# A change to a kernel

A Trainium2 kernel in Tile for eight cores. Each change is traced through the code before it is run; then its result is given, and at the end why.

## The inputs

From the reference program:

~~~python
kernel_name = 'mk_sandwich_d1_jaxref_r8_185eba'
~~~

The reference program's inputs, by name, type and shape, before any split over the cores:

~~~text
L0_attn_x: bfloat16 [8, 512, 128]
L0_attn_ln1_w: bfloat16 [128]
L0_attn_Wq: bfloat16 [128, 128]
L0_attn_Wk: bfloat16 [128, 128]
L0_attn_Wv: bfloat16 [128, 128]
L0_attn_rel_bias: bfloat16 [32, 16]
L0_attn_scale: bfloat16 [16]
L0_attn_Wo: bfloat16 [128, 128]
L0_attn_ln2_w: bfloat16 [128]
L0_attn_W1: bfloat16 [128, 512]
L0_attn_W2: bfloat16 [512, 128]
L0_ffn_router_w: bfloat16 [8, 128]
L0_ffn_gate_w: bfloat16 [8, 352, 128]
L0_ffn_up_w: bfloat16 [8, 352, 128]
L0_ffn_down_w: bfloat16 [8, 128, 352]
~~~

## The kernel

This version passes the check below.

~~~python
import math
from contextlib import ExitStack
import ml_dtypes
import numpy as np
from concourse import bass, mybir
from concourse.libnrt import (
    PhysicalAddress,
    get_dma_mask_from_physical,
    logical_to_physical_core_id,
)
BF = mybir.dt.bfloat16
F32 = mybir.dt.float32
AF = mybir.ActivationFunctionType
ALU = mybir.AluOpType
AX = mybir.AxisListType
ET = mybir.EngineType
CORES = ("core_a", "core_b", "hbm")
NSYNC = mybir.DependencyInfo(mybir.DependencyClass.NoSync, mybir.DependencyReason.DATA)
def input_shard_spec():
    return {
        "L0_attn_x": (CORES, None, None),
        "L0_ffn_gate_w": (CORES, None, None),
        "L0_ffn_up_w": (CORES, None, None),
        "L0_ffn_down_w": (CORES, None, None),
    }
def _bucket(d):
    if d < 16:
        return d
    return min(16 + int(np.float32(np.log(np.float32(d) / np.float32(16))) / np.float32(math.log(8.0)) * np.float32(16)), 31)
C_ID, C_BLK, C_SEL0, C_MASK = 0, 128, 256, 384
C_END = 388
def _consts():
    a = np.zeros((128, C_END), np.float32)
    p = np.arange(128)
    a[p, C_ID + p] = 1.0
    a[:, C_BLK:C_BLK + 128] = (p[:, None] // 8 == p[None, :] // 8)
    for c in range(4):
        a[:, C_MASK + c] = (p // 8) % 4 == c
    a[:, C_SEL0] = 1.0
    b = np.zeros((32, 256), np.float32)
    for i in range(256):
        b[_bucket(i + 1), i] += 1.0
        b[31, i] -= 1.0
    return [v.astype(ml_dtypes.bfloat16) for v in (a, b)]
def kernel(tc, ins, outs):
    nc = tc.nc
    x = ins["L0_attn_x"]
    out = outs[0]
    ca, cb = _consts()
    ca_d = nc.inline_tensor(ca, name="ca_d")
    cb_d = nc.inline_tensor(cb, name="cb_d")
    def raw(i):
        return i.ins if hasattr(i, "ins") else i
    def dep(frm, to):
        tc.add_manual_dep(raw(frm), raw(to).name, NSYNC, reason="order")
    es = ExitStack()
    with es:
        cp = es.enter_context(tc.sbuf_pool(name="cp", bufs=1))
        wk = es.enter_context(tc.sbuf_pool(name="wk", bufs=2))
        pp = es.enter_context(tc.sbuf_pool(name="pp", bufs=8))
        dr = es.enter_context(tc.tile_pool(name="dr", bufs=1, space=bass.MemoryType.DRAM))
        es2 = ExitStack()
        ps_m = es2.enter_context(tc.psum_pool(name="ps_m", bufs=3))
        ps_s = es2.enter_context(tc.psum_pool(name="ps_s", bufs=2))
        ps_y = es2.enter_context(tc.psum_pool(name="ps_y", bufs=1))
        misc = [ps_m]
        def mtile(shape, dt=F32):
            return misc[0].tile(shape, dt, name="mm", tag="m")
        mine = cp.tile([128, 1152], BF, name="mine")
        every = cp.tile([128, 8, 1152], BF, name="every")
        gb = [cp.tile([128, 8, 256], BF, name=f"gb{h}") for h in range(2)]
        tcc = es.enter_context(tc.collective(replica_groups=[list(range(8))], shared_outs=[every[:], gb[0][:], gb[1][:]], sems=3))
        nc.scalar.preload_act_table_set("natural_log_exp_and_others")
        xs = cp.tile([128, 4, 128], BF, name="xs")
        nc.sync.dma_start(out=xs[:].rearrange("p (h t) d -> p h (t d)", h=2), in_=x[0, :, :].rearrange("(h p t) d -> p h (t d)", h=2, t=2))
        sc32 = cp.tile([32, 16], BF, name="sc32")
        nc.scalar.dma_start(out=sc32[:], in_=ins["L0_attn_scale"][:].partition_broadcast(32))
        relb = cp.tile([32, 16], BF, name="relb")
        nc.scalar.dma_start(out=relb[:], in_=ins["L0_attn_rel_bias"][:, :])
        cst = cp.tile([128, C_END], BF, name="cst")
        nc.sync.dma_start(out=cst[:], in_=ca_d[:, :])
        oh = cp.tile([32, 256], BF, name="oh")
        nc.sync.dma_start(out=oh[:], in_=cb_d[:, :])
        wqkv = cp.tile([128, 3, 128], BF, name="wqkv")
        ln1 = cp.tile([128, 1], BF, name="ln1")
        sch = cp.tile([128, 1], BF, name="sch")
        nc.gpsimd.dma_start(out=ln1[:], in_=ins["L0_attn_ln1_w"][:].unsqueeze(1))
        nc.gpsimd.dma_start(out=wqkv[:, 0, :], in_=ins["L0_attn_Wq"][:, :])
        nc.gpsimd.dma_start(out=wqkv[:, 1, :], in_=ins["L0_attn_Wk"][:, :])
        nc.gpsimd.dma_start(out=sch[:], in_=ins["L0_attn_scale"][:].unsqueeze(1).broadcast_to([16, 8]))
        nc.gpsimd.dma_start(out=wqkv[:, 2, :], in_=ins["L0_attn_Wv"][:, :])
        ga = cp.tile([128, 3, 128], BF, name="ga")
        ua = cp.tile([128, 3, 128], BF, name="ua")
        da = cp.tile([128, 352], BF, name="da")
        wo = cp.tile([128, 128], BF, name="wo")
        w1 = cp.tile([128, 512], BF, name="w1")
        w2 = cp.tile([128, 4, 128], BF, name="w2")
        ln2 = cp.tile([128, 1], BF, name="ln2")
        rw = cp.tile([8, 128], BF, name="rw")
        fm = cp.tile([128, 8], F32, name="fm")
        eps6 = cp.tile([128, 1], F32, name="eps6")
        halfm = cp.tile([128, 2], F32, name="halfm")
        vx = cp.tile([128, 4, 16, 9], BF, name="vx")
        fsb = cp.tile([16, 384], BF, name="fsb")
        fdr = dr.tile([16, 384], BF, name="fdr")
        ee = cp.tile([128, 16, 256], BF, name="ee")
        qm = cp.tile([128, 2, 4, 256], BF, name="qm")
        rbs = cp.tile([32, 16], F32, name="rbs")
        rbh = cp.tile([32, 2, 16], BF, name="rbh")
        st = cp.tile([128, 4, 6], F32, name="st")
        mv = cp.tile([128, 4, 2], F32, name="mv")
        vv = cp.tile([128, 2, 4], F32, name="vv")
        rab = cp.tile([128, 2, 4], F32, name="rab")
        xn = cp.tile([128, 4, 128], BF, name="xn")
        xl = cp.tile([128, 4, 128], F32, name="xl")
        xlb = cp.tile([128, 4, 128], BF, name="xlb")
        xnT = cp.tile([128, 512], BF, name="xnT")
        xr = cp.tile([128, 512], BF, name="xr")
        qn = cp.tile([128, 512], BF, name="qn")
        kn = cp.tile([128, 512], BF, name="kn")
        ktm = cp.tile([128, 4, 512], BF, name="ktm")
        ident = cst[:, C_ID:C_ID + 128]
        blk1 = cst[:, C_BLK:C_BLK + 128]
        perm = lambda a: a.rearrange("b (j c) -> b c j", c=4)
        fap = fdr[:]
        def rev(kb, n):
            a = xnT[:]
            return bass.AP(a.tensor, a.offset + kb * 128 + 127, [list(a.ap[0]), [128, n], [-1, 128]])
        def bns(hf):
            for t in range(2):
                nc.vector.bn_stats(out=st[:, hf * 2 + t, :], in_=xs[:, hf * 2 + t, :])
        def stats(hf):
            bns(hf)
            stats2(hf)
        def stats2(hf):
            for t in range(2):
                nc.vector.bn_aggr(out=mv[:, hf * 2 + t, :], in_=st[:, hf * 2 + t, :])
            h2 = slice(hf * 2, hf * 2 + 2)
            nc.vector.tensor_scalar(out=vv[:, 0, h2], in0=mv[:, h2, 1], scalar1=1.0 + 1e-6, scalar2=1e-11, op0=ALU.mult, op1=ALU.add)
            nc.vector.tensor_scalar(out=vv[:, 1, h2], in0=mv[:, h2, 1], scalar1=1e-5, scalar2=None, op0=ALU.add)
            nc.scalar.activation(out=vv[:, :, h2], in_=vv[:, :, h2], func=AF.Ln)
            nc.scalar.activation(out=rab[:, :, h2], in_=vv[:, :, h2], func=AF.Exp, scale=-0.5)
        def normx(hf):
            for t in range(2):
                b = hf * 2 + t
                nc.vector.tensor_scalar(out=xn[:, b, :], in0=xs[:, b, :], scalar1=mv[:, b, 0:1], scalar2=rab[:, 0, b:b + 1], op0=ALU.subtract, op1=ALU.mult)
            xnp = mtile([128, 2, 128], BF)
            for t in range(2):
                nc.tensor.transpose(out=xnp[:, t, :], in_=xn[:, hf * 2 + t, :], identity=ident)
            return xnp
        def evacx(hf, xnp):
            hs = slice(hf * 256, hf * 256 + 256)
            nc.vector.tensor_scalar(out=xnT[:, hs].rearrange("p (q t) -> p t q", t=2), in0=xnp[:], scalar1=fm[:, 4:5], scalar2=None, op0=ALU.mult)
        def proj(hf):
            hs = slice(hf * 256, hf * 256 + 256)
            qk = mtile([128, 512])
            nc.tensor.matmul(out=qk[:, 0:256], lhsT=wqkv[:, 0, :], rhs=xnT[:, hs], start=True, stop=True)
            nc.tensor.matmul(out=qk[:, 256:512], lhsT=wqkv[:, 1, :], rhs=rev(hf * 2, 2), start=True, stop=True)
            sq = wk.tile([128, 512], BF, name="sq")
            nc.scalar.activation(out=sq[:], in_=qk[:], func=AF.Square)
            sm_ = ps_y.tile([128, 512], F32, name="qs", tag="yp")
            nc.tensor.matmul(out=sm_[:], lhsT=blk1, rhs=sq[:], start=True, stop=True)
            rr = wk.tile([128, 512], F32, name="rr")
            nc.scalar.activation(out=rr[:], in_=sm_[:], func=AF.Ln, bias=eps6[:])
            nc.scalar.activation(out=rr[:], in_=rr[:], func=AF.Exp, scale=-0.5)
            return qk, rr
        def qkn(hf, qk, rr, part=0):
            hs = slice(hf * 256, hf * 256 + 256)
            def ktmask(c):
                nc.vector.tensor_scalar(out=ktm[:, c, hs], in0=kn[:, hs], scalar1=fm[:, c:c + 1], scalar2=None, op0=ALU.mult)
            def knorm():
                nc.vector.tensor_tensor(out=kn[:, hs], in0=qk[:, 256:512], in1=rr[:, 256:512], op=ALU.mult)
            def qnorm():
                nc.vector.scalar_tensor_tensor(out=qn[:, hs], in0=qk[:, 0:256], scalar=fm[:, 6:7], in1=rr[:, 0:256], op0=ALU.mult, op1=ALU.mult)
                for j in range(4):
                    p4 = slice(32 * j, 32 * j + 32)
                    if hf == 0 and j >= 2:
                        nc.scalar.activation(out=qm[p4, hf, j, :], in_=qn[p4, hs], func=AF.Copy)
                    else:
                        nc.vector.tensor_copy(out=qm[p4, hf, j, :], in_=qn[p4, hs])
            if hf == 0:
                qnorm()
                knorm()
                for c in range(4):
                    ktmask(c)
            else:
                qnorm()
                yield
                knorm()
                yield
                for c in range(4):
                    ktmask(c)
                    if c % 2:
                        yield
            yield
        def vproj(hf):
            hs = slice(hf * 256, hf * 256 + 256)
            nc.vector.tensor_copy(out=xr[:, hs].rearrange("p (n k) -> p n k", n=2), in_=rev(hf * 2, 2))
            v_ps = mtile([128, 2, 128])
            for t in range(2):
                nc.tensor.matmul(out=v_ps[:, t, :], lhsT=xr[:, (hf * 2 + t) * 128:(hf * 2 + t + 1) * 128], rhs=wqkv[:, 2, :], start=True, stop=True)
            return v_ps
        def vevac(hf, v_ps):
            nc.vector.tensor_copy(out=vx[:, hf * 2:hf * 2 + 2, :, 0:8], in_=v_ps[:].rearrange("p k (h d) -> p k h d", h=16))
        ms_ = es.enter_context(tc.manual_schedule(engines={ET.DVE, ET.PE, ET.Activation}))
        if True:
            nc.vector.memset(eps6[:], 1e-6)
            nc.vector.memset(halfm[:], -0.5)
            nc.vector.memset(vx[:], 1.0)
            nc.vector.memset(fsb[:, 0:128], 0.0)
            nc.vector.memset(qm[:], 0.0)
            stats(0)
            nc.vector.tensor_tensor(out=rbs[:].rearrange("b (c j) -> b c j", c=4), in0=perm(relb[:]), in1=perm(sc32[:]), op=ALU.mult)
            nc.vector.tensor_copy(out=rbh[:, 0, :], in_=rbs[:])
            nc.vector.tensor_tensor(out=rbh[:, 1, :], in0=rbs[:], in1=rbh[:, 0, :], op=ALU.subtract)
            fps = mtile([16, 256])
            for i in range(2):
                nc.tensor.matmul(out=fps[:], lhsT=rbh[:, i, :], rhs=oh[:], start=i == 0, stop=i == 1)
            nc.scalar.activation(out=fsb[:, 128:384], in_=fps[:], func=AF.Exp)
            nc.sync.dma_start(out=fdr[:], in_=fsb[:])
            for c in range(4):
                src = bass.AP(fap.tensor, fap.offset + c * 4 * 384, [[1, 128], [384, 4], [1, 256]])
                nc.sync.dma_start(out=ee[:, c * 4:c * 4 + 4, :], in_=src)
            xnp0 = normx(0)
            nc.vector.tensor_copy(out=fm[:, 4:5], in_=ln1[:])
            bns(1)
            evacx(0, xnp0)
            stats2(1)
            qk0, rr0 = proj(0)
            nc.vector.tensor_copy(out=fm[:, 0:4], in_=cst[:, C_MASK:C_MASK + 4])
            nc.vector.tensor_copy(out=fm[:, 6:7], in_=sch[:])
            xnp1 = normx(1)
            v0 = vproj(0)
            evacx(1, xnp1)
            vevac(0, v0)
            list(qkn(0, qk0, rr0))
            qk1, rr1 = proj(1)
            v1 = vproj(1)
            vevac(1, v1)
        kv1 = qkn(1, qk1, rr1)
        nc.gpsimd.dma_start(out=wo[:], in_=ins["L0_attn_Wo"][:, :])
        nc.gpsimd.dma_start(out=w1[:], in_=ins["L0_attn_W1"][:, :])
        nc.gpsimd.dma_start(out=w2[:], in_=ins["L0_attn_W2"][:, :].rearrange("(c p) d -> p c d", p=128))
        nc.gpsimd.dma_start(out=ln2[:], in_=ins["L0_attn_ln2_w"][:].unsqueeze(1))
        for t, n in ((ga, "gate_w"), (ua, "up_w")):
            w = ins["L0_ffn_" + n]
            nc.gpsimd.dma_start(out=t[:, 0:2, :], in_=w[0, 0:256, :].rearrange("(c p) h -> p c h", p=128))
            nc.gpsimd.dma_start(out=t[0:96, 2, :], in_=w[0, 256:352, :])
        nc.gpsimd.dma_start(out=da[:], in_=ins["L0_ffn_down_w"][0, :, :])
        nc.gpsimd.dma_start(out=rw[:], in_=ins["L0_ffn_router_w"][:, :])
        for t in range(4):
            nc.gpsimd.tensor_scalar(out=xl[:, t, :], in0=xs[:, t, :], scalar1=mv[:, t, 0:1], scalar2=rab[:, 1, t:t + 1], op0=ALU.subtract, op1=ALU.mult)
        nc.gpsimd.tensor_copy(out=xlb[:], in_=xl[:])
        nc.gpsimd.memset(mine[:, 1024:1152], 0.0)
        nc.gpsimd.memset(mine[:, 352:384], 0.0)
        nc.gpsimd.memset(mine[:, 736:768], 0.0)
        x1 = cp.tile([128, 4, 128], F32, name="x1")
        rT = cp.tile([128, 8], BF, name="rT")
        last_exp = []
        def weights():
            for i, t in ((0, ga), (1, ua)):
                wp = mtile([128, 384], BF)
                for c in range(3):
                    n = 128 if c < 2 else 96
                    nc.tensor.transpose(out=wp[:, c * 128:c * 128 + n], in_=t[0:n, c, :], identity=ident[0:n, 0:n])
                nc.vector.tensor_copy(out=mine[:, i * 384:i * 384 + 352], in_=wp[:, 0:352])
                yield
            wp = mtile([128, 384], BF)
            for c in range(3):
                n = 128 if c < 2 else 96
                nc.tensor.transpose(out=wp[0:n, c * 128:c * 128 + 128], in_=da[:, c * 128:c * 128 + n], identity=ident)
            nc.vector.tensor_copy(out=mine[:, 768:1024], in_=wp[:, 0:256])
            nc.vector.tensor_copy(out=mine[0:96, 1024:1152], in_=wp[0:96, 256:384])
            inc = tcc.remote_dma_broadcast_einops(every[:], mine[:], remote_sem=tcc.sems[0], repeat="R p f -> S p R f")
            tcc.wait_inc(tcc.sems[0], inc, acquire=[every[:]])
            yield
            nc.vector.tensor_copy(out=fm[:, 5:6], in_=ln2[:])
            rtp = mtile([128, 8], BF)
            nc.tensor.transpose(out=rtp[:], in_=rw[:], identity=ident[0:8, 0:8])
            nc.vector.tensor_copy(out=rT[:], in_=rtp[:])
            yield
        def ln_stats(srcs, tag):
            n = len(srcs)
            s6 = wk.tile([128, 2, 6], F32, name="s6" + tag)
            m2 = wk.tile([128, 2, 2], F32, name="m2" + tag)
            ve = wk.tile([128, 2], F32, name="ve" + tag)
            rs = wk.tile([128, 2], F32, name="rs" + tag)
            for t in range(n):
                nc.vector.bn_stats(out=s6[:, t, :], in_=srcs[t])
            for t in range(n):
                nc.vector.bn_aggr(out=m2[:, t, :], in_=s6[:, t, :])
            nc.vector.tensor_scalar(out=ve[:, 0:n], in0=m2[:, 0:n, 1], scalar1=1e-5, scalar2=None, op0=ALU.add)
            nc.gpsimd.tensor_tensor(out=rs[:, 0:n], in0=ve[:, 0:n], in1=halfm[:, 0:n], op=ALU.pow)
            return m2, rs
        units = []
        for hf in range(2):
            if hf:
                for kb in range(2):
                    units += [(hf, kb, c) for c in range(4)]
            for c in (0, 2):
                units += [(hf, 2 * hf, c), (hf, 2 * hf, c + 1), (hf, 2 * hf + 1, c)]
        pts = {}
        sps = {}
        yps = {}
        first = {}
        def S(n):
            hf, kb, c = units[n]
            sp = ps_s.tile([128, 2, 512], F32, name="ss", tag="s")
            sps[n] = sp
            for i in range(2):
                if kb == 2 * hf + 1:
                    nc.tensor.matmul(out=sp[:, i, :], lhsT=ktm[:, c + i, kb * 128:(kb + 1) * 128], rhs=qm[:, hf, :, 128:256], start=True, stop=True)
                else:
                    nc.tensor.matmul(out=sp[:, i, :], lhsT=ktm[:, c, kb * 128:(kb + 1) * 128], rhs=qm[:, hf, 2 * i:2 * i + 2, :], start=True, stop=True)
        def EX(n):
            pt = pp.tile([128, 1024], BF, name="pt", tag="pt")
            pts[n] = pt
            last_exp[:] = [nc.scalar.activation(out=pt[:], in_=sps[n][:].rearrange("p a b -> p (a b)"), func=AF.Exp)]
        def EM(n):
            hf, kb, c = units[n]
            pt = pts[n]
            if kb == 2 * hf + 1:
                nc.vector.tensor_tensor(out=pt[:].rearrange("p (h q) -> p h q", h=8), in0=pt[:].rearrange("p (h q) -> p h q", h=8), in1=ee[:, c * 4:c * 4 + 8, 0:128], op=ALU.mult)
            elif kb == 2 * hf:
                nc.vector.tensor_tensor(out=pt[:].rearrange("p (h q) -> p h q", h=4), in0=pt[:].rearrange("p (h q) -> p h q", h=4), in1=ee[:, c * 4:c * 4 + 4, :], op=ALU.mult)
            elif kb == 1:
                p3 = pt[:].rearrange("p (h q) -> p h q", h=4)[:, :, 0:128]
                nc.vector.tensor_tensor(out=p3, in0=p3, in1=ee[:, c * 4:c * 4 + 4, 128:256], op=ALU.mult)
        def acc_mm(hf, o, l, r):
            mm = nc.tensor.matmul(out=o, lhsT=l, rhs=r, start=hf not in first, stop=False, skip_group_check=True)
            if hf not in first:
                first[hf] = mm
            else:
                dep(mm, first[hf])
        def PV(n):
            hf, kb, c = units[n]
            if hf not in yps:
                yps[hf] = ps_y.tile([128, 2, 16, 9], F32, name="yp", tag="yp")
            for i in range(8):
                if kb == 2 * hf + 1:
                    b, h = 1, 4 * (i % 4) + c + i // 4
                else:
                    b, h = i % 2, 4 * (i // 2) + c
                acc_mm(hf, yps[hf][:, b, h, :], pts[n][:, i * 128:(i + 1) * 128], vx[:, kb, h, :])
            if n == 5:
                for kb in range(4):
                    acc_mm(0, yps[0][:, 0, :, :].rearrange("p h d -> p (h d)"), cst[:, C_SEL0:C_SEL0 + 128], vx[:, kb, :, :].rearrange("p h d -> p (h d)"))
        xhTs, lgs, mxs, dgs = {}, {}, {}, {}
        def post(hf):
            yp = yps[hf]
            b2 = slice(hf * 2, hf * 2 + 2)
            rd = wk.tile([128, 2, 16], F32, name="rd")
            nc.vector.reciprocal(out=rd[:], in_=yp[:, :, :, 8])
            yy = wk.tile([128, 2, 16, 8], BF, name="yy")
            nc.vector.tensor_tensor(out=yy[:], in0=yp[:, :, :, 0:8], in1=rd[:].unsqueeze(3).broadcast_to([128, 2, 16, 8]), op=ALU.mult)
            yield
            yt_ps = mtile([128, 256], BF)
            for t in range(2):
                nc.tensor.transpose(out=yt_ps[:, t * 128:(t + 1) * 128], in_=yy[:, t, :, :].rearrange("p h d -> p (h d)"), identity=ident)
            yT = wk.tile([128, 256], BF, name="yT")
            nc.vector.tensor_copy(out=yT[:], in_=yt_ps[:])
            yield
            y2t_ps = mtile([128, 256])
            for t in range(2):
                nc.tensor.matmul(out=y2t_ps[:, t:256:2], lhsT=xlb[:, hf * 2 + t, :], rhs=ident, start=t == 0, stop=False, skip_group_check=True)
            nc.tensor.matmul(out=y2t_ps[:], lhsT=wo[:], rhs=yT[:], start=False, stop=True, skip_group_check=True)
            y2T = wk.tile([128, 256], BF, name="y2T")
            nc.scalar.activation(out=y2T[:], in_=y2t_ps[:], func=AF.Copy, scale=fm[:, 5:6])
            o_ps = mtile([128, 2, 128])
            for t in range(2):
                nc.tensor.matmul(out=o_ps[:, t, :], lhsT=yT[:, t:256:2], rhs=wo[:], start=True, stop=True)
            yield
            hT = wk.tile([128, 4, 256], BF, name="hT")
            y2 = wk.tile([128, 2, 128], F32, name="y2")
            ssq = wk.tile([128, 2], F32, name="ssq")
            junk = wk.tile([128, 2, 128], F32, name="junk")
            r2 = wk.tile([128, 2], F32, name="r2")
            nc.vector.tensor_tensor(out=y2[:], in0=o_ps[:], in1=xl[:, b2, :], op=ALU.add)
            for t in range(2):
                nc.vector.scalar_tensor_tensor(out=junk[:, t, :], in0=y2[:, t, :], scalar=1.0 / 128, in1=y2[:, t, :], op0=ALU.mult, op1=ALU.mult, accum_out=ssq[:, t:t + 1])
            for g in range(2):
                h_ps = mtile([128, 2, 256])
                for i in range(2):
                    ch = g * 2 + i
                    nc.tensor.matmul(out=h_ps[:, i, :], lhsT=w1[:, ch * 128:(ch + 1) * 128], rhs=y2T[:], start=True, stop=True)
                if g == 1:
                    nc.scalar.activation(out=hT[:, g * 2:g * 2 + 2, :], in_=h_ps[:], func=AF.Relu)
                else:
                    nc.vector.tensor_scalar(out=hT[:, g * 2:g * 2 + 2, :], in0=h_ps[:], scalar1=0.0, scalar2=None, op0=ALU.max)
                yield
            nc.vector.tensor_scalar(out=ssq[:], in0=ssq[:], scalar1=1e-6, scalar2=None, op0=ALU.add)
            nc.gpsimd.tensor_tensor(out=r2[:], in0=ssq[:], in1=halfm[:], op=ALU.pow)
            aa = wk.tile([128, 2, 128], F32, name="aa")
            xm = wk.tile([128, 2, 128], F32, name="xm")
            xhl = wk.tile([128, 2, 2, 128], BF, name="xhl")
            lg = wk.tile([128, 2, 8], F32, name="lg")
            mx = wk.tile([128, 2, 8], F32, name="mx")
            xhT = wk.tile([128, 2, 2, 128], BF, name="xhT")
            xhTs[hf], lgs[hf], mxs[hf] = xhT, lg, mx
            z_ps = mtile([128, 2, 128])
            for t in range(2):
                for ch in range(4):
                    nc.tensor.matmul(out=z_ps[:, t, :], lhsT=hT[:, ch, t:256:2], rhs=w2[:, ch, :], start=ch == 0, stop=ch == 3)
            yield
            for t in range(2):
                nc.vector.scalar_tensor_tensor(out=aa[:, t, :], in0=z_ps[:, t, :], scalar=r2[:, t:t + 1], in1=y2[:, t, :], op0=ALU.mult, op1=ALU.add)
            m2, rs = ln_stats([aa[:, t, :] for t in range(2)], "a")
            yield
            for t in range(2):
                nc.vector.tensor_scalar(out=aa[:, t, :], in0=aa[:, t, :], scalar1=m2[:, t, 0:1], scalar2=None, op0=ALU.subtract)
            for t in range(2):
                nc.vector.scalar_tensor_tensor(out=x1[:, hf * 2 + t, :], in0=aa[:, t, :], scalar=rs[:, t:t + 1], in1=xs[:, hf * 2 + t, :], op0=ALU.mult, op1=ALU.add)
            m2, rs = ln_stats([x1[:, hf * 2 + t, :] for t in range(2)], "b")
            yield
            for t in range(2):
                nc.vector.tensor_scalar(out=xm[:, t, :], in0=x1[:, hf * 2 + t, :], scalar1=m2[:, t, 0:1], scalar2=None, op0=ALU.subtract)
            for t in range(2):
                nc.vector.tensor_scalar(out=xhl[:, t, 0, :], in0=xm[:, t, :], scalar1=rs[:, t:t + 1], scalar2=None, op0=ALU.mult)
            xht_ps = mtile([128, 2, 2, 128], BF)
            for t in range(2):
                nc.vector.scalar_tensor_tensor(out=xhl[:, t, 1, :], in0=xm[:, t, :], scalar=rs[:, t:t + 1], in1=xhl[:, t, 0, :], op0=ALU.mult, op1=ALU.subtract)
            for i in range(2):
                for t in range(2):
                    nc.tensor.transpose(out=xht_ps[:, i, t, :], in_=xhl[:, t, i, :], identity=ident)
            nc.vector.tensor_copy(out=xhT[:], in_=xht_ps[:])
            yield
            l_ps = mtile([128, 2, 8])
            for t in range(2):
                for i in range(2):
                    nc.tensor.matmul(out=l_ps[:, t, :], lhsT=xhT[:, i, t, :], rhs=rT[:], start=i == 0, stop=i == 1)
            nc.vector.tensor_copy(out=lg[:], in_=l_ps[:])
            for t in range(2):
                nc.vector.max(out=mx[:, t, :], in_=lg[:, t, :])
            dl = wk.tile([128, 2, 8], F32, name="dl")
            nc.vector.tensor_tensor(out=dl[:], in0=lg[:], in1=mx[:, :, 0:1].broadcast_to([128, 2, 8]), op=ALU.subtract)
            yield
            ex = wk.tile([128, 2, 8], F32, name="ex")
            th = wk.tile([128, 2, 8], F32, name="th")
            nc.scalar.activation(out=th[:], in_=dl[:], func=AF.Tanh, scale=0.5)
            dn = wk.tile([128, 2, 8], F32, name="dn")
            nc.vector.tensor_scalar(out=dn[:], in0=th[:], scalar1=-1.0, scalar2=1.0, op0=ALU.mult, op1=ALU.add)
            nc.vector.reciprocal(out=dn[:], in_=dn[:])
            nc.vector.scalar_tensor_tensor(out=ex[:], in0=th[:], scalar=1.0, in1=dn[:], op0=ALU.add, op1=ALU.mult)
            sm = wk.tile([128, 2], F32, name="sm")
            nc.vector.tensor_reduce(out=sm[:], in_=ex[:], axis=AX.X, op=ALU.add)
            mk = wk.tile([128, 2, 8], F32, name="mk")
            for t in range(2):
                nc.vector.scalar_tensor_tensor(out=mk[:, t, :], in0=lg[:, t, :], scalar=mx[:, t, 1:2], in1=ex[:, t, :], op0=ALU.is_ge, op1=ALU.mult)
            rsm = wk.tile([128, 2], F32, name="rsm")
            nc.vector.reciprocal(out=rsm[:], in_=sm[:])
            wts = wk.tile([128, 2, 8], BF, name="wts")
            nc.vector.tensor_tensor(out=wts[:], in0=mk[:], in1=rsm[:].unsqueeze(2).broadcast_to([128, 2, 8]), op=ALU.mult)
            dg = wk.tile([128, 2, 8, 128], BF, name="dg")
            dgs[hf] = dg
            for t in range(2):
                nc.gpsimd.affine_select(out=dg[:, t, :, :], in_=wts[:, t, :].unsqueeze(2).broadcast_to([128, 8, 128]), pattern=[[0, 8], [-1, 128]],
                                        compare_op=ALU.is_equal, fill=0.0, base=0, channel_multiplier=1)
            yield
        obs = [cp.tile([128, 2, 128], BF, name=f"ob{h}") for h in range(2)]
        def moe(hf):
            xr_ = xhTs[hf][:, 0, :, :].rearrange("p t k -> p (t k)")
            ob = obs[hf]
            acc = ps_a.tile([128, 2, 128], F32, name="acc")
            hhs = {}
            mos = {}
            mss = {}
            fst = {}
            def gu(p):
                g = ps_g.tile([128, 2, 256], F32, name="g")
                u = ps_u.tile([128, 2, 256], F32, name="u")
                ch = [((2 * p + i) // 3, (2 * p + i) % 3) for i in range(2)]
                for i, (e, c) in enumerate(ch):
                    nc.tensor.matmul(out=g[:, i, :], lhsT=every[:, e, c * 128:(c + 1) * 128], rhs=xr_, start=True, stop=True)
                for i, (e, c) in enumerate(ch):
                    nc.tensor.matmul(out=u[:, i, :], lhsT=every[:, e, 384 + c * 128:384 + (c + 1) * 128], rhs=xr_, start=True, stop=True)
                sg = wk.tile([128, 2, 256], BF, name="sg", bufs=4)
                nc.scalar.activation(out=sg[:], in_=g[:], func=AF.Silu)
                hh = wk.tile([128, 2, 256], BF, name="hh", bufs=5)
                hhs[p] = hh
                if p % 4 == 2:
                    ub = wk.tile([128, 2, 256], BF, name="ub", bufs=2)
                    nc.scalar.activation(out=ub[:], in_=u[:], func=AF.Copy)
                    nc.gpsimd.tensor_tensor(out=hh[:], in0=ub[:], in1=sg[:], op=ALU.mult)
                else:
                    nc.vector.tensor_tensor(out=hh[:], in0=u[:], in1=sg[:], op=ALU.mult)
            def mo(e, c):
                n = 128 if c < 2 else 96
                if c == 0:
                    mos[e] = ps_o.tile([128, 2, 128], F32, name="mo")
                q = e * 3 + c
                for t in range(2):
                    mm = nc.tensor.matmul(out=mos[e][:, t, :], lhsT=hhs[q // 2][0:n, q % 2, t * 128:(t + 1) * 128], rhs=every[0:n, e, 768 + c * 128:768 + (c + 1) * 128],
                                          start=(c == 0 and t == 0), stop=(c == 2), skip_group_check=True)
                    if c == 0 and t == 0:
                        fst[e] = mm
                    elif c == 0:
                        dep(mm, fst[e])
            def ms(e):
                m = wk.tile([128, 2, 128], BF, name="ms", bufs=8)
                mss[e] = m
                nc.scalar.activation(out=m[:], in_=mos[e][:], func=AF.Copy)
            def accu(e):
                for t in range(2):
                    mm = nc.tensor.matmul(out=acc[:, t, :], lhsT=dgs[hf][:, t, e, :], rhs=mss[e][:, t, :], start="a" not in fst, stop=(e == 7), skip_group_check=True)
                    if "a" not in fst:
                        fst["a"] = mm
                    elif e == 0:
                        dep(mm, fst["a"])
            for p in range(14):
                if p < 12:
                    gu(p)
                m = p - 2
                if m >= 0:
                    r, e0 = m % 3, 2 * (m // 3)
                    if r == 0:
                        mo(e0, 0)
                        mo(e0, 1)
                    elif r == 1:
                        mo(e0, 2)
                        ms(e0)
                    else:
                        mo(e0 + 1, 0)
                        mo(e0 + 1, 1)
                        mo(e0 + 1, 2)
                        ms(e0 + 1)
                        accu(e0)
                    if r == 0 and e0 > 0:
                        accu(e0 - 1)
                yield
            accu(7)
            yield
            un = wk.tile([128, 2, 128], F32, name="un")
            m2, rs = ln_stats([acc[:, t, :] for t in range(2)], "c")
            for t in range(2):
                nc.vector.tensor_scalar(out=un[:, t, :], in0=acc[:, t, :], scalar1=m2[:, t, 0:1], scalar2=None, op0=ALU.subtract)
            for t in range(2):
                nc.vector.scalar_tensor_tensor(out=ob[:, t, :], in0=un[:, t, :], scalar=rs[:, t:t + 1], in1=x1[:, hf * 2 + t, :], op0=ALU.mult, op1=ALU.add)
            send(hf, ob)
            yield
        def send(hf, ob):
            obf = ob[:].rearrange("p t d -> p (t d)")
            for arm in tc.SwitchCoreId([ET.Pool, ET.SP], n=512):
                rank = arm.logical % 8
                me = int(arm) % 128
                if rank == 0:
                    tot = 0
                    for r in range(1, 8):
                        s = logical_to_physical_core_id(arm.logical + r, arm.node_id_4, trn_type="TRN2")
                        tot += bin(get_dma_mask_from_physical(s, me)).count("1")
                    nc.sync.dma_start(out=out[0, hf * 256:(hf + 1) * 256, :].rearrange("(p t) d -> p (t d)", t=2), in_=obf)
                    tcc.wait_inc(tcc.sems[1 + hf], tot, acquire=[gb[hf][:]])
                    nc.sync.dma_start(out=out[1:8, hf * 256:(hf + 1) * 256, :].rearrange("r (p t) d -> p r (t d)", t=2), in_=gb[hf][:, 1:8, :])
                else:
                    dst = logical_to_physical_core_id(arm.logical - rank, arm.node_id_4, trn_type="TRN2")
                    pa = PhysicalAddress.from_phys(dst)
                    tcc.remote_dma(gb[hf][:, rank, :], obf, remote_sem=tcc.sems[1 + hf], pid=pa.pnc, routing_id=pa.rid,
                                   dma_engine_mask=get_dma_mask_from_physical(me, dst))
        def adv(g, n=1):
            for _ in range(n):
                next(g, None)
        W = weights()
        P0 = None
        for k in range(20):
            S(k)
            EX(k)
            if k == 2:
                adv(kv1)
            if k >= 1:
                EM(k - 1)
            if k == 6:
                PV(3)
                PV(4)
            elif k == 7:
                PV(5)
            elif k == 8:
                pass
            elif k == 9:
                PV(6)
                PV(7)
            elif k >= 10:
                PV(k - 2)
            elif k >= 3:
                PV(k - 3)
            if k in (4, 6, 7, 8):
                adv(kv1)
            if 5 <= k <= 8:
                adv(W)
            if k == 8:
                P0 = post(0)
            if k >= 8:
                adv(P0)
        EM(19)
        for n in (18, 19):
            PV(n)
        es2.close()
        def pool(n, b):
            return es.enter_context(tc.psum_pool(name=n, bufs=b, reuse_waits="tile"))
        misc[0] = pool("ps_m2", 2)
        ps_o = pool("ps_o", 1)
        ps_a = pool("ps_a", 1)
        ps_g = pool("ps_g", 2)
        ps_u = pool("ps_u", 2)
        P1 = post(1)
        adv(P1)
        adv(P0)
        M0 = moe(0)
        for m in range(14):
            adv(M0)
            adv(P1)
        M1 = moe(1)
        adv(M1)
        adv(M0)
        adv(M1)
        adv(M0)
        for m in range(20):
            adv(M1)
~~~

## The check

Each version is built for the chip and then run in the instruction-level simulator with its race detector on. The run must end, and the outputs must be finite and agree with the reference within bounds. A version can fail by a data race, a semaphore race, a deadlock, NaN or inf, wrong values, a read of memory that it has not written, or a refusal by the build. The simulator fills memory that was never written with NaN and refuses most reads of bytes that still belong to an earlier tile. Tile gives a tile its slot at its first write; tiles of one tag take their slots in the order in which the code first writes them, while other ready work may be reordered; a deadlock over slots is found when the kernel is built.

## Change 1, to the kernel above

~~~diff
--- before.py
+++ after.py
@@ -98,6 +98,8 @@
         ln2 = cp.tile([128, 1], BF, name="ln2")
         rw = cp.tile([8, 128], BF, name="rw")
         fm = cp.tile([128, 8], F32, name="fm")
+        idf = cp.tile([128, 128], F32, name="idf")
+        ec = cp.tile([128, 16], F32, name="ec")
         eps6 = cp.tile([128, 1], F32, name="eps6")
         halfm = cp.tile([128, 2], F32, name="halfm")
         vx = cp.tile([128, 4, 16, 9], BF, name="vx")
@@ -151,20 +153,27 @@
         def evacx(hf, xnp):
             hs = slice(hf * 256, hf * 256 + 256)
             nc.vector.tensor_scalar(out=xnT[:, hs].rearrange("p (q t) -> p t q", t=2), in0=xnp[:], scalar1=fm[:, 4:5], scalar2=None, op0=ALU.mult)
+        qks, rrs = {}, {}
         def proj(hf):
             hs = slice(hf * 256, hf * 256 + 256)
             qk = mtile([128, 512])
+            qks[hf] = qk
             nc.tensor.matmul(out=qk[:, 0:256], lhsT=wqkv[:, 0, :], rhs=xnT[:, hs], start=True, stop=True)
             nc.tensor.matmul(out=qk[:, 256:512], lhsT=wqkv[:, 1, :], rhs=rev(hf * 2, 2), start=True, stop=True)
             sq = wk.tile([128, 512], BF, name="sq")
             nc.scalar.activation(out=sq[:], in_=qk[:], func=AF.Square)
+            yield
             sm_ = ps_y.tile([128, 512], F32, name="qs", tag="yp")
+            rr = wk.tile([128, 512], F32, name="rr")
+            rrs[hf] = rr
             nc.tensor.matmul(out=sm_[:], lhsT=blk1, rhs=sq[:], start=True, stop=True)
-            rr = wk.tile([128, 512], F32, name="rr")
             nc.scalar.activation(out=rr[:], in_=sm_[:], func=AF.Ln, bias=eps6[:])
-            nc.scalar.activation(out=rr[:], in_=rr[:], func=AF.Exp, scale=-0.5)
-            return qk, rr
-        def qkn(hf, qk, rr, part=0):
+            for i in range(2):
+                c = slice(i * 256, i * 256 + 256)
+                nc.scalar.activation(out=rr[:, c], in_=rr[:, c], func=AF.Exp, scale=-0.5)
+            yield
+        def qkn(hf):
+            qk, rr = qks[hf], rrs[hf]
             hs = slice(hf * 256, hf * 256 + 256)
             def ktmask(c):
                 nc.vector.tensor_scalar(out=ktm[:, c, hs], in0=kn[:, hs], scalar1=fm[:, c:c + 1], scalar2=None, op0=ALU.mult)
@@ -206,6 +215,7 @@
         if True:
             nc.vector.memset(eps6[:], 1e-6)
             nc.vector.memset(halfm[:], -0.5)
+            nc.vector.memset(ec[:], math.e)
             nc.vector.memset(vx[:], 1.0)
             nc.vector.memset(fsb[:, 0:128], 0.0)
             nc.vector.memset(qm[:], 0.0)
@@ -226,18 +236,16 @@
             bns(1)
             evacx(0, xnp0)
             stats2(1)
-            qk0, rr0 = proj(0)
+            list(proj(0))
             nc.vector.tensor_copy(out=fm[:, 0:4], in_=cst[:, C_MASK:C_MASK + 4])
             nc.vector.tensor_copy(out=fm[:, 6:7], in_=sch[:])
             xnp1 = normx(1)
             v0 = vproj(0)
             evacx(1, xnp1)
             vevac(0, v0)
-            list(qkn(0, qk0, rr0))
-            qk1, rr1 = proj(1)
-            v1 = vproj(1)
-            vevac(1, v1)
-        kv1 = qkn(1, qk1, rr1)
+            list(qkn(0))
+            pj1 = proj(1)
+            next(pj1)
         nc.gpsimd.dma_start(out=wo[:], in_=ins["L0_attn_Wo"][:, :])
         nc.gpsimd.dma_start(out=w1[:], in_=ins["L0_attn_W1"][:, :])
         nc.gpsimd.dma_start(out=w2[:], in_=ins["L0_attn_W2"][:, :].rearrange("(c p) d -> p c d", p=128))
@@ -248,6 +256,7 @@
             nc.gpsimd.dma_start(out=t[0:96, 2, :], in_=w[0, 256:352, :])
         nc.gpsimd.dma_start(out=da[:], in_=ins["L0_ffn_down_w"][0, :, :])
         nc.gpsimd.dma_start(out=rw[:], in_=ins["L0_ffn_router_w"][:, :])
+        nc.gpsimd.tensor_copy(out=idf[:], in_=ident)
         for t in range(4):
             nc.gpsimd.tensor_scalar(out=xl[:, t, :], in0=xs[:, t, :], scalar1=mv[:, t, 0:1], scalar2=rab[:, 1, t:t + 1], op0=ALU.subtract, op1=ALU.mult)
         nc.gpsimd.tensor_copy(out=xlb[:], in_=xl[:])
@@ -255,7 +264,7 @@
         nc.gpsimd.memset(mine[:, 352:384], 0.0)
         nc.gpsimd.memset(mine[:, 736:768], 0.0)
         x1 = cp.tile([128, 4, 128], F32, name="x1")
-        rT = cp.tile([128, 8], BF, name="rT")
+        rT = cp.tile([128, 8], F32, name="rT")
         last_exp = []
         def weights():
             for i, t in ((0, ga), (1, ua)):
@@ -325,7 +334,7 @@
                 nc.vector.tensor_tensor(out=pt[:].rearrange("p (h q) -> p h q", h=4), in0=pt[:].rearrange("p (h q) -> p h q", h=4), in1=ee[:, c * 4:c * 4 + 4, :], op=ALU.mult)
             elif kb == 1:
                 p3 = pt[:].rearrange("p (h q) -> p h q", h=4)[:, :, 0:128]
-                nc.vector.tensor_tensor(out=p3, in0=p3, in1=ee[:, c * 4:c * 4 + 4, 128:256], op=ALU.mult)
+                nc.gpsimd.tensor_tensor(out=p3, in0=p3, in1=ee[:, c * 4:c * 4 + 4, 128:256], op=ALU.mult)
         def acc_mm(hf, o, l, r):
             mm = nc.tensor.matmul(out=o, lhsT=l, rhs=r, start=hf not in first, stop=False, skip_group_check=True)
             if hf not in first:
@@ -345,7 +354,7 @@
             if n == 5:
                 for kb in range(4):
                     acc_mm(0, yps[0][:, 0, :, :].rearrange("p h d -> p (h d)"), cst[:, C_SEL0:C_SEL0 + 128], vx[:, kb, :, :].rearrange("p h d -> p (h d)"))
-        xhTs, lgs, mxs, dgs = {}, {}, {}, {}
+        xhTs, dgs = {}, {}
         def post(hf):
             yp = yps[hf]
             b2 = slice(hf * 2, hf * 2 + 2)
@@ -365,7 +374,10 @@
                 nc.tensor.matmul(out=y2t_ps[:, t:256:2], lhsT=xlb[:, hf * 2 + t, :], rhs=ident, start=t == 0, stop=False, skip_group_check=True)
             nc.tensor.matmul(out=y2t_ps[:], lhsT=wo[:], rhs=yT[:], start=False, stop=True, skip_group_check=True)
             y2T = wk.tile([128, 256], BF, name="y2T")
-            nc.scalar.activation(out=y2T[:], in_=y2t_ps[:], func=AF.Copy, scale=fm[:, 5:6])
+            if hf == 0:
+                nc.vector.tensor_scalar(out=y2T[:], in0=y2t_ps[:], scalar1=fm[:, 5:6], scalar2=None, op0=ALU.mult)
+            else:
+                nc.scalar.activation(out=y2T[:], in_=y2t_ps[:], func=AF.Copy, scale=fm[:, 5:6])
             o_ps = mtile([128, 2, 128])
             for t in range(2):
                 nc.tensor.matmul(out=o_ps[:, t, :], lhsT=yT[:, t:256:2], rhs=wo[:], start=True, stop=True)
@@ -377,13 +389,16 @@
             r2 = wk.tile([128, 2], F32, name="r2")
             nc.vector.tensor_tensor(out=y2[:], in0=o_ps[:], in1=xl[:, b2, :], op=ALU.add)
             for t in range(2):
-                nc.vector.scalar_tensor_tensor(out=junk[:, t, :], in0=y2[:, t, :], scalar=1.0 / 128, in1=y2[:, t, :], op0=ALU.mult, op1=ALU.mult, accum_out=ssq[:, t:t + 1])
+                if hf == 0:
+                    nc.vector.scalar_tensor_tensor(out=junk[:, t, :], in0=y2[:, t, :], scalar=1.0 / 128, in1=y2[:, t, :], op0=ALU.mult, op1=ALU.mult, accum_out=ssq[:, t:t + 1])
+                else:
+                    nc.scalar.activation(out=junk[:, t, :], in_=y2[:, t, :], func=AF.Square, scale=128.0 ** -0.5, accum_out=ssq[:, t:t + 1])
             for g in range(2):
                 h_ps = mtile([128, 2, 256])
                 for i in range(2):
                     ch = g * 2 + i
                     nc.tensor.matmul(out=h_ps[:, i, :], lhsT=w1[:, ch * 128:(ch + 1) * 128], rhs=y2T[:], start=True, stop=True)
-                if g == 1:
+                if (hf == 1) or g == 1:
                     nc.scalar.activation(out=hT[:, g * 2:g * 2 + 2, :], in_=h_ps[:], func=AF.Relu)
                 else:
                     nc.vector.tensor_scalar(out=hT[:, g * 2:g * 2 + 2, :], in0=h_ps[:], scalar1=0.0, scalar2=None, op0=ALU.max)
@@ -391,12 +406,12 @@
             nc.vector.tensor_scalar(out=ssq[:], in0=ssq[:], scalar1=1e-6, scalar2=None, op0=ALU.add)
             nc.gpsimd.tensor_tensor(out=r2[:], in0=ssq[:], in1=halfm[:], op=ALU.pow)
             aa = wk.tile([128, 2, 128], F32, name="aa")
-            xm = wk.tile([128, 2, 128], F32, name="xm")
-            xhl = wk.tile([128, 2, 2, 128], BF, name="xhl")
+            xh = wk.tile([128, 2, 128], F32, name="xh")
             lg = wk.tile([128, 2, 8], F32, name="lg")
             mx = wk.tile([128, 2, 8], F32, name="mx")
-            xhT = wk.tile([128, 2, 2, 128], BF, name="xhT")
-            xhTs[hf], lgs[hf], mxs[hf] = xhT, lg, mx
+            xhT = wk.tile([128, 256], BF, name="xhT")
+            xhf = wk.tile([128, 256], F32, name="xhf")
+            xhTs[hf] = xhT
             z_ps = mtile([128, 2, 128])
             for t in range(2):
                 for ch in range(4):
@@ -413,34 +428,25 @@
             m2, rs = ln_stats([x1[:, hf * 2 + t, :] for t in range(2)], "b")
             yield
             for t in range(2):
-                nc.vector.tensor_scalar(out=xm[:, t, :], in0=x1[:, hf * 2 + t, :], scalar1=m2[:, t, 0:1], scalar2=None, op0=ALU.subtract)
-            for t in range(2):
-                nc.vector.tensor_scalar(out=xhl[:, t, 0, :], in0=xm[:, t, :], scalar1=rs[:, t:t + 1], scalar2=None, op0=ALU.mult)
-            xht_ps = mtile([128, 2, 2, 128], BF)
-            for t in range(2):
-                nc.vector.scalar_tensor_tensor(out=xhl[:, t, 1, :], in0=xm[:, t, :], scalar=rs[:, t:t + 1], in1=xhl[:, t, 0, :], op0=ALU.mult, op1=ALU.subtract)
-            for i in range(2):
-                for t in range(2):
-                    nc.tensor.transpose(out=xht_ps[:, i, t, :], in_=xhl[:, t, i, :], identity=ident)
+                nc.vector.tensor_scalar(out=xh[:, t, :], in0=x1[:, hf * 2 + t, :], scalar1=m2[:, t, 0:1], scalar2=rs[:, t:t + 1], op0=ALU.subtract, op1=ALU.mult)
+            yield
+            xht_ps = mtile([128, 256])
+            for t in range(2):
+                nc.tensor.transpose(out=xht_ps[:, t * 128:(t + 1) * 128], in_=xh[:, t, :], identity=idf[:])
             nc.vector.tensor_copy(out=xhT[:], in_=xht_ps[:])
+            nc.scalar.activation(out=xhf[:], in_=xht_ps[:], func=AF.Copy)
             yield
             l_ps = mtile([128, 2, 8])
             for t in range(2):
-                for i in range(2):
-                    nc.tensor.matmul(out=l_ps[:, t, :], lhsT=xhT[:, i, t, :], rhs=rT[:], start=i == 0, stop=i == 1)
+                nc.tensor.matmul(out=l_ps[:, t, :], lhsT=xhf[:, t * 128:(t + 1) * 128], rhs=rT[:], start=True, stop=True)
             nc.vector.tensor_copy(out=lg[:], in_=l_ps[:])
             for t in range(2):
                 nc.vector.max(out=mx[:, t, :], in_=lg[:, t, :])
             dl = wk.tile([128, 2, 8], F32, name="dl")
             nc.vector.tensor_tensor(out=dl[:], in0=lg[:], in1=mx[:, :, 0:1].broadcast_to([128, 2, 8]), op=ALU.subtract)
-            yield
             ex = wk.tile([128, 2, 8], F32, name="ex")
-            th = wk.tile([128, 2, 8], F32, name="th")
-            nc.scalar.activation(out=th[:], in_=dl[:], func=AF.Tanh, scale=0.5)
-            dn = wk.tile([128, 2, 8], F32, name="dn")
-            nc.vector.tensor_scalar(out=dn[:], in0=th[:], scalar1=-1.0, scalar2=1.0, op0=ALU.mult, op1=ALU.add)
-            nc.vector.reciprocal(out=dn[:], in_=dn[:])
-            nc.vector.scalar_tensor_tensor(out=ex[:], in0=th[:], scalar=1.0, in1=dn[:], op0=ALU.add, op1=ALU.mult)
+            nc.gpsimd.tensor_tensor(out=ex[:].rearrange("p t e -> p (t e)"), in0=ec[:], in1=dl[:].rearrange("p t e -> p (t e)"), op=ALU.pow)
+            yield
             sm = wk.tile([128, 2], F32, name="sm")
             nc.vector.tensor_reduce(out=sm[:], in_=ex[:], axis=AX.X, op=ALU.add)
             mk = wk.tile([128, 2, 8], F32, name="mk")
@@ -458,13 +464,14 @@
             yield
         obs = [cp.tile([128, 2, 128], BF, name=f"ob{h}") for h in range(2)]
         def moe(hf):
-            xr_ = xhTs[hf][:, 0, :, :].rearrange("p t k -> p (t k)")
+            xr_ = xhTs[hf][:]
             ob = obs[hf]
             acc = ps_a.tile([128, 2, 128], F32, name="acc")
             hhs = {}
             mos = {}
             mss = {}
             fst = {}
+            onpool = (1, 4, 7, 10) if hf == 0 else (2, 7)
             def gu(p):
                 g = ps_g.tile([128, 2, 256], F32, name="g")
                 u = ps_u.tile([128, 2, 256], F32, name="u")
@@ -477,9 +484,13 @@
                 nc.scalar.activation(out=sg[:], in_=g[:], func=AF.Silu)
                 hh = wk.tile([128, 2, 256], BF, name="hh", bufs=5)
                 hhs[p] = hh
-                if p % 4 == 2:
+                ub = None
+                if p in onpool:
                     ub = wk.tile([128, 2, 256], BF, name="ub", bufs=2)
                     nc.scalar.activation(out=ub[:], in_=u[:], func=AF.Copy)
+                return u, ub, sg, hh
+            def gate(p, u, ub, sg, hh):
+                if p in onpool:
                     nc.gpsimd.tensor_tensor(out=hh[:], in0=ub[:], in1=sg[:], op=ALU.mult)
                 else:
                     nc.vector.tensor_tensor(out=hh[:], in0=u[:], in1=sg[:], op=ALU.mult)
@@ -508,7 +519,9 @@
                         dep(mm, fst["a"])
             for p in range(14):
                 if p < 12:
-                    gu(p)
+                    a4 = gu(p)
+                    yield
+                    gate(p, *a4)
                 m = p - 2
                 if m >= 0:
                     r, e0 = m % 3, 2 * (m // 3)
@@ -560,9 +573,15 @@
                 next(g, None)
         W = weights()
         P0 = None
+        kv1 = None
         for k in range(20):
             S(k)
             EX(k)
+            if k == 0:
+                next(pj1)
+                kv1 = qkn(1)
+                v1 = vproj(1)
+                vevac(1, v1)
             if k == 2:
                 adv(kv1)
             if k >= 1:
@@ -572,25 +591,29 @@
                 PV(4)
             elif k == 7:
                 PV(5)
+                P0 = post(0)
+                adv(P0)
             elif k == 8:
                 pass
             elif k == 9:
                 PV(6)
                 PV(7)
-            elif k >= 10:
+            elif 10 <= k < 12:
                 PV(k - 2)
+            elif k == 12:
+                pass
+            elif k >= 13:
+                PV(k - 3)
             elif k >= 3:
                 PV(k - 3)
-            if k in (4, 6, 7, 8):
+            if k in (4, 9, 10):
                 adv(kv1)
-            if 5 <= k <= 8:
+            if 9 <= k <= 12:
                 adv(W)
-            if k == 8:
-                P0 = post(0)
-            if k >= 8:
+            if k >= 8 and k not in (15, 17, 19):
                 adv(P0)
         EM(19)
-        for n in (18, 19):
+        for n in (17, 18, 19):
             PV(n)
         es2.close()
         def pool(n, b):
@@ -601,16 +624,22 @@
         ps_g = pool("ps_g", 2)
         ps_u = pool("ps_u", 2)
         P1 = post(1)
+        adv(P0)
         adv(P1)
         adv(P0)
         M0 = moe(0)
-        for m in range(14):
+        for m in range(26):
             adv(M0)
-            adv(P1)
+            if m < 2:
+                adv(P0)
+            if m % 2 == 0 and m not in (14, 18):
+                adv(P1)
         M1 = moe(1)
-        adv(M1)
+        adv(M1, 2)
         adv(M0)
-        adv(M1)
+        adv(P1)
+        adv(M1, 2)
         adv(M0)
-        for m in range(20):
+        adv(P1, 4)
+        for m in range(40):
             adv(M1)
~~~

### Trace

1. The hunks, in order.
- New SBUF tiles `idf` [128,128] F32 and `ec` [128,16] F32 in `cp`.
- `proj` becomes a generator with two yields; `qks`, `rrs` hold its tiles (PSUM tags "m" and "yp", `wk` tile `rr`); the Exp is split into two column halves.
- `qkn(hf)` reads those dicts.
- `ec` gets a memset. The second half of `proj(1)`, `vproj(1)` and `vevac(1)` move into trip k=0.
- `idf` is filled by Pool from `ident`; `rT` becomes F32.
- The `elif kb == 1` branch of `EM` (reached only for hf 1) moves to Pool.
- `post`: y2T on DVE for hf 0; the sum of squares on ACT for hf 1; both Relus on ACT for hf 1; an fp32 transpose and router replace the hi/lo pair; a Pool pow replaces Tanh; there is one more yield.
- `moe`: `gate` is split from `gu` by a yield; `onpool` is chosen by hf.
- Main loop: new trips for `kv1`, `W`, `P0` and `PV`; new tail counts for `P0`, `P1`, `M0`, `M1`.

2. `proj`: does `rr` exist before `qkn` reads it? `list(proj(0))` runs both segments before `list(qkn(0))`. For half 1, `next(pj1)` runs before the loop and once more at k=0, after S(0) and EX(0); only then is `kv1 = qkn(1)` made, and its body starts at k=2. PE order is QK matmuls, S(0), then the `blk1` matmul, which waits for `sq`, whose Square precedes EX(0) on ACT. No cycle arises.

3. Tag "yp" has one slot. Its first writes in order are `qs` of half 0, `qs` of half 1 (k=0), `yps[0]` in PV(0) at k=3, and `yps[1]` in PV(6) at k=9. Is `yps[0]` finished before k=9? Its last writer is PV(5) at k=7, which includes the four `C_SEL0` matmuls, and its readers, the reciprocal and the `yy` multiply, are in P0's first segment, also at k=7. The slot frees.

4. `kv1` trips: `qnorm` at k=2, `knorm` at k=4, ktmask 0,1 at k=9, ktmask 2,3 at k=10. The units are numbered 0–5 for hf 0, 6–9 for (1,0,c), 10–13 for (1,1,c) and 14–19 for kb 2 and 3. S(6) first reads `qm[:, 1]`, written at k=2. S(14) first reads `ktm` columns 256 upward, finished at k=10. Both are in order. `qk1` holds one "m" slot until k=4 while `v1` takes another of the three; P0 first needs an "m" slot at k=8.

5. PV trips: 0–2 at k=3–5, 3 and 4 at k=6, 5 at k=7, 6 and 7 at k=9, 8 at k=10, 9 at k=11, none at k=12, 10–16 at k=13–19, then 17, 18, 19. Every unit occurs once. EM(k-1) precedes each use; a PV after a Pool multiply has a tracked dependency through `pt`. At most about four `pt` tiles are pending against eight slots.

6. `W` trips now. The segments of `weights` are: gate; up; down plus broadcast; then `nc.vector.tensor_copy(out=fm[:, 5:6], in_=ln2[:])` with `rT`. Formerly `5 <= k <= 8` ran the fourth segment at k=8, before P0's first advance. Now `9 <= k <= 12` runs it at k=12. Who reads `fm[:, 5:6]`, and when?

7. P0 advances at k=7 (segment 1: `rd`, `yy`), at k=8 (segment 2: `yt_ps`, `yT`) and at k=9 (segment 3). Segment 3 for hf 0 holds `nc.vector.tensor_scalar(out=y2T[:], in0=y2t_ps[:], scalar1=fm[:, 5:6], ...)`. So the read is emitted at k=9. At k=9 `adv(W)` comes first, but that is only its first segment, the gate transposes. The write is emitted three trips later.

8. Could column 5 be filled elsewhere? `fm` is a `cp` tile with one buffer and eight columns. The writes are `fm[:, 4:5]` from `ln1`, `fm[:, 0:4]` from the masks, `fm[:, 6:7]` from `sch`, and `fm[:, 5:6]` only in `weights`. No memset covers `fm`, and no hunk adds a write to column 5. The DMA into `ln2` fills `ln2`, not `fm`.

9. Could scheduling put the write first? Both instructions are on DVE, and `manual_schedule` names DVE, so code order stands. Moreover the later copy is a write after a read of the same bytes; dependency tracking keeps it behind the read, not before it. On every schedule the scalar operand is memory that nothing has written, filled with NaN in the simulator. From there `y2T`, the W1 matmul, `hT` and x1 would be affected.

10. The rest, briefly. `rT` is written at k=12; P0 reaches the router in segment 11, after the loop (advances at 7–14, 16, 18 make ten, then two more make twelve), so it is in order. The fp32 transpose writes an fp32 PSUM tile from an fp32 input and `idf`, and the Trainium skill says a transpose writes the input dtype uncast. Pool operands (`ec`, `dl`, `ex`, `pt`, `ee`, `ub`, `sg`) are all SBUF, so Pool's ban on PSUM is kept.

11. Tail counts. P1 has one advance before the loop and eleven inside it (m = 0,2,4,6,8,10,12,16,20,22,24), making the twelve segments. M0 has 24 segments for p<12 and two more, making 26, then `accu(7)` and the final one after. M1's `xhT` exists by then, and its first `acc` write is after M0's accumulator is read. `hh` is first written in `gate`, two trips before `mo` reads it. These close.

12. Weighing: the only fault found is certain, at k=9, on every core: `scalar1=fm[:, 5:6]` precedes its sole writer at k=12. The first thing to go wrong is the read of never-written bytes. It would show as NaN in `y2T` if the simulator reports the value instead of the read, which makes E the neighbouring label. The forecast is failure by an unwritten read.

Verdict before the run: it reads memory that it has not written, or goes out of bounds (chance of passing: 3 in 100).

### Result

The version read memory that it had not written, or went out of bounds.

~~~text
concourse.bass_interp.WorkerFailure: Worker process crashed during simulation: 1 (exit code 1), 2 (exit code 1), 3 (exit code 1), 4 (exit code 1), 5 (exit code 1), 6 (exit code 1), 7 (exit code 1), 8 (exit code 1)
Worker 1 raised RuntimeError: Attempt to read data for sbuf tensor fm_148 (id: 26) accessed memory that's uninitialized
(The other workers' errors are in this exception's `raised`, and on stderr.)
~~~

## Trying a fix

Steps 6 to 9 already found this fault. `fm_148` in the message is `fm`: `post(0)` reads `fm[:, 5:6]` at k=9, while `weights` first writes it at k=12. A repair can put that DVE write before P0 reads it; k=7, where P0 is made, does so without moving the broadcast.

~~~diff
--- before.py
+++ after.py
@@ -284,5 +284,4 @@
             tcc.wait_inc(tcc.sems[0], inc, acquire=[every[:]])
             yield
-            nc.vector.tensor_copy(out=fm[:, 5:6], in_=ln2[:])
             rtp = mtile([128, 8], BF)
             nc.tensor.transpose(out=rtp[:], in_=rw[:], identity=ident[0:8, 0:8])
@@ -592,4 +591,5 @@
             elif k == 7:
                 PV(5)
+                nc.vector.tensor_copy(out=fm[:, 5:6], in_=ln2[:])
                 P0 = post(0)
                 adv(P0)
~~~

The copy now stands on DVE at k=7, two trips before its first reader, and also precedes the reader in `post(1)`. The load of `ln2` depends on nothing later in the loop, so the wait adds no cycle. No tile, slot or space total changes, and `rT` is still written at k=12 before the router. What remains is a second fault in the reordered trips or the fp32 router that the first one hid; the counts recounted above close. Chance of passing: 88 in 100.

The patched version passed the check.

The passing run bears out that this was the only fault the check could find; the patched version was not run on a chip. The patch cures it: the scalar column now holds `ln2` before either half's `post` reads it. It gives up no part of the change; only the copy's wait for the `ln2` load now stands earlier on DVE. The top of `weights`' first segment, at k=9 ahead of `adv(P0)`, would also serve.

## Why change 1 failed

The deciding rule, that most operands, this scalar among them, need their bytes written before the read, comes from the code and the message. In the passing kernel the fourth segment of `weights` ran at k=8 and the third segment of `post(0)` at k=10, so the copy came first and Tile's tracked dependency covered the ACT reader.

A chip would be harmed (not run): the Trainium skill gives the Vector queue as strict FIFO, so half 0 would be scaled by leftover bytes.

The trace in hindsight. The forecast was right. Steps 6 and 7 decided it, and steps 8 and 9, which rule out another writer and a reordering, hold. The recount agrees: ten `P0` advances by the end of the loop and two more before `M0` is made (the two at `m < 2` find it finished), eleven `P1` advances inside the `M0` loop, and 26 yields of `M0` for p = 0 to 13.

Step 1 is loose in one place, since `qks` and `rrs` hold only `qk` and `rr`, and the "yp" tile `sm_` is kept in neither.

The result settles step 12's doubt: the simulator refuses the read itself before any NaN travels on. The trace named no second fault, and the patched version's pass is consistent with steps 2 to 5, 10 and 11.

To carry over. When a change moves the trips at which generators advance, list for each tile or column the segment that first writes it and every segment that reads it, and compare the trip numbers and, within one trip, the order of the calls, above all where a setup copy sits at the end of a generator that now starts later.
